# A change to a kernel

A Trainium2 kernel in Tile. Each change is traced through the code before it is run; then its result is given, and at the end why.

## The inputs

The reference program's inputs, by name, type and shape:

~~~text
L0_attn_x: float32 [8, 256, 128]
L0_attn_in_w: float32 [256, 128]
L0_attn_in_b: float32 [256]
L0_attn_conv_w: float32 [256, 1, 4]
L0_attn_conv_b: float32 [256]
L0_attn_xp_w: float32 [32, 256]
L0_attn_xp_b: float32 [32]
L0_attn_out_w: float32 [128, 16]
L0_attn_out_b: float32 [128]
L0_ffn_w1_w: float32 [512, 128]
L0_ffn_w1_s: float32 [512]
L0_ffn_w2_w: float32 [512, 128]
L0_ffn_w2_s: float32 [512]
L0_ffn_h1_w: float32 [512, 512]
L0_ffn_h1_s: float32 [512]
L0_ffn_h2_w: float32 [512, 512]
L0_ffn_h2_s: float32 [512]
L0_ffn_w3_w: float32 [128, 512]
L0_ffn_w3_s: float32 [128]
L1_attn_wq: float32 [128, 1024]
L1_attn_wk: float32 [128, 1024]
L1_attn_wv: float32 [128, 1024]
L1_attn_wo: float32 [1024, 128]
L1_attn_W1: float32 [16, 64, 64]
L1_attn_b1: float32 [16, 1, 64]
L1_attn_theta: float32 [16, 64, 1]
L1_attn_theta_bias: float32 [16, 1, 1]
L1_attn_alpha: float32 [64]
L1_attn_gamma: float32 [16, 1, 64]
L1_attn_beta: float32 [16, 1, 64]
L1_ffn_gate_w: float32 [8, 128]
L1_ffn_gate_b: float32 [8]
L1_ffn_w1: float32 [8, 128, 512]
L1_ffn_b1: float32 [8, 512]
L1_ffn_w2: float32 [8, 512, 128]
L1_ffn_b2: float32 [8, 128]
L1_ffn_sw1: float32 [128, 512]
L1_ffn_sb1: float32 [512]
L1_ffn_sw2: float32 [512, 128]
L1_ffn_sb2: float32 [128]
~~~

## The kernel

This version passes the check below. Parts that the changes do not touch are left out, as marked.

~~~python
from contextlib import ExitStack
import numpy as np
import concourse.bacc as bacc
import concourse.bass as bass
import concourse.tile as tile
from concourse import mybir
from concourse._compat import with_exitstack
from concourse.bass_utils import run_bass_kernel_spmd
from concourse.masks import make_identity
F32 = mybir.dt.float32
AF = mybir.ActivationFunctionType
ALU = mybir.AluOpType
AX = mybir.AxisListType
P = 128
B, S, D = 8, 256, 128
NS = 16
DI = 256
FF = 512
NX = 3 * NS
H, HD, K = 16, 64, 64
HH = H // 2
NCH = S // K
NBP = B // 2
HC = H * HD
E = 8
NE = E + 1
TB = NBP * P
NT = NCH * NBP
NJ = 2 * B * S // P + E - 1
GJ = 3
NG = NJ // GJ
CAP = B * S + P
NXG = E * CAP + (NJ - 2 * B * S // P) * P
ROW = D + 2
SLOTS = (5, 2, 1, 4, 0, 3)
EARLY, ROUTE = 6, 5
AT_SILU, AT_SILU_1, AT_XP = 7, 10, 11
FFN = ((0, 2), (1, 11), (2, 16), (3, 3), (4, 4))
SHARED = ((4, 3), (5, 4), (14, 4), (15, 2), (16, 3))
ROUTED = ((6, 5), (7, 4), (8, 6), (9, 5), (10, 4), (11, 6), (12, 5), (13, 3), (14, 2))
RESULTS = ((15, 2), (16, 4), (17, 2))
C_EW2, C_EB1, C_EB2 = FF, 2 * FF, 2 * FF + 4
NEW = C_EB2 + D
I32 = mybir.dt.int32
C_INB, C_CW, C_CB = 0, 2, 10
C_W1S, C_W2S, C_H1S, C_H2S = 12, 16, 20, 24
C_ALPHA, C_INVK, C_XPB = 28, 29, 30
NCOL = C_XPB + 1
R_B1, R_BE = 0, HC
R_G, R_TH = 0, HC
@with_exitstack
def tile_two_layers(ctx: ExitStack, tc: tile.TileContext, t: dict, out: bass.AP):
    nc = tc.nc
    const = ctx.enter_context(tc.tile_pool(name="const", bufs=1))
    small = ctx.enter_context(tc.tile_pool(name="small", bufs=2))
    ps1 = ctx.enter_context(tc.tile_pool(name="ps1", bufs=4, space=bass.MemoryType.PSUM))
    ps2 = ctx.enter_context(tc.tile_pool(name="ps2", bufs=2, space=bass.MemoryType.PSUM))
    side = {}
    side_ctx = ExitStack()
    side["ffn"] = side_ctx.enter_context(tc.tile_pool(name="ffn", bufs=1, side="right"))
    def bank(name):
        return ps1.tile([P, 512], F32, tag="bank", name=name)
    def two_banks(name):
        return ps2.tile([P, 2, 512], F32, tag="two", name=name)
    def resident(name, shape):
        return const.tile(shape, F32, tag=name, name=name)
    def resident_i(name, shape):
        return const.tile(shape, I32, tag=name, name=name)
    def load(name, shape, pool=const):
        sb = pool.tile(shape, F32, tag=name, name=name)
        nc.sync.dma_start(out=sb, in_=t[name])
        return sb
# ... lines 73 to 75 left out
    nc.gpsimd.memset(neg_half, -0.5)
    block_ones = resident("block_ones", [P, P])
    nc.gpsimd.memset(block_ones, 0.0)
    nc.gpsimd.memset(block_ones[0:64, 0:64], 1.0)
    nc.gpsimd.memset(block_ones[64:128, 64:128], 1.0)
    earlier = resident("earlier", [P, P])
    nc.gpsimd.memset(earlier, 1.0)
# ... lines 83 to 104 left out
    x1 = [resident(f"x1_{n}", [P, NBP, D]) for n in range(NCH)]
    xnT = [resident(f"xnT_{n}", [P, NBP, P]) for n in range(NCH)]
    xg_dram = tc.dram_tile([NXG, ROW], F32, name="xg_dram")
    y_dram = tc.dram_tile([2 * B * S, D], F32, name="y_dram")
    xp_dram = tc.dram_tile([2, NBP, NX, S], F32, name="xp_dram")
    turn = []
    def transfer(**what):
        ins = nc.gpsimd.indirect_dma_start(**what).ins
        tc.add_manual_dep(
            ins, turn[0].name,
            mybir.DependencyInfo(mybir.DependencyClass.NoSync, mybir.DependencyReason.DATA),
            reason="in turn",
        )
        return ins
    def rsqrt(dst, src, scale, eps, width):
        v = small.tile([P, H], F32, tag="rs_v", name="rs_v")
        nc.gpsimd.tensor_scalar(v[:, :width], src, scale, eps, ALU.mult, ALU.add)
        turn[:] = [nc.gpsimd.tensor_tensor(dst, v[:, :width], neg_half[:, :width], ALU.pow).ins]
    pending = []
    def later(f):
        pending.append(f)
    def flush():
        now, pending[:] = pending[:], []
        for f in now:
            f()
    def flush_all():
        while pending:
            flush()
    def ln_stats(src):
        st = small.tile([P, NBP, 6], F32, tag="ln_st", name="ln_st")
        mv = small.tile([P, NBP, 2], F32, tag="ln_mv", name="ln_mv")
        for i in range(NBP):
            nc.vector.bn_stats(st[:, i, :], src[:, i, :])
        for i in range(NBP):
            nc.vector.bn_aggr(mv[:, i, :], st[:, i, :])
        rstd = small.tile([P, NBP], F32, tag="ln_r", name="ln_r")
        rsqrt(rstd, mv[:, :, 1], 1.0, 1e-5, NBP)
        return mv, rstd
    def ln_apply_T(src, stats, xn, dstT):
        mv, rstd = stats
        pt = bank("ln_pt").rearrange("p (i q) -> p i q", i=NBP)
        for i in range(NBP):
            nc.vector.tensor_scalar(
                xn[:, i, :], src[:, i, :], mv[:, i, 0:1], rstd[:, i : i + 1], ALU.subtract, ALU.mult
            )
            nc.tensor.transpose(pt[:, i, :], xn[:, i, :], ident)
        nc.scalar.copy(dstT, pt)
    ffn = side["ffn"]
    nc.sync.dma_start(out=x1[0], in_=t["x"][0])
# ... lines 154 to 157 left out
    def empty_rows(pool):
        rows = pool.tile([P, ROW], F32, tag="empty", name="empty", bufs=1)
        nc.gpsimd.memset(rows, 0.0)
        nc.gpsimd.memset(rows[:, D : D + 1], float(2 * B * S))
        nc.gpsimd.memset(rows[:, D + 1 : ROW], -1.0)
        return rows
# ... lines 164 to 172 left out
    kc = resident("kc", [P, D])
    gw = resident("gw", [P, E + H])
    ready = []
    def scatter(tt, k, rows):
        ins = transfer(
            out=xg_dram,
            out_offset=bass.IndirectOffsetOnAxis(ap=slot[:, tt, k : k + 1], axis=0),
            in_=rows,
            in_offset=None,
        )
        tc.declare_no_dep(ins, group="scatter", reason="distinct rows")
        tc.add_to_no_dep_group("scatter", ins)
    def ffn_steps(n):
        s = {}
        def first(m):
            if m == 0:
                s["g"] = ffn.tile([P, 4, TB], F32, tag="g", name="g", bufs=2)
            ms = slice(m * P, (m + 1) * P)
            p1 = bank("p1")
            nc.tensor.matmul(p1, lhsT=w1[:, ms], rhs=xnT[n], start=True, stop=True)
            p2 = bank("p2")
            nc.tensor.matmul(p2, lhsT=w2[:, ms], rhs=xnT[n], start=True, stop=True)
            gs = ffn.tile([P, TB], F32, tag="gs", name="gs", bufs=2)
            nc.scalar.activation(gs, p1, AF.Silu, scale=cols[:, C_W1S + m : C_W1S + m + 1])
# ... lines 197 to 201 left out
        def hidden(w, c, src, dst, m):
            if m == 0:
                s[dst] = ffn.tile([P, 4, TB], F32, tag="g", name=dst, bufs=2)
            pm = bank("pm")
            for k in range(4):
                nc.tensor.matmul(
                    pm, lhsT=w[:, k, m * P : (m + 1) * P], rhs=s[src][:, k, :],
                    start=(k == 0), stop=(k == 3),
                )
            nc.scalar.activation(s[dst][:, m, :], pm, AF.Gelu, scale=cols[:, c + m : c + m + 1])
        def mix(half):
            if half == 0:
                s["po"] = bank("po0")
            for bp in (2 * half, 2 * half + 1):
                for k in range(4):
                    nc.tensor.matmul(
                        s["po"][:, bp * D : (bp + 1) * D], lhsT=s["g2"][:, k, bp * P : (bp + 1) * P],
                        rhs=w3[:, k, :], start=(bp == 0 and k == 0), stop=False,
                    )
        def join():
            nc.tensor.matmul(
                s["po"], lhsT=ysp[:, n].rearrange("p x k -> p (x k)"),
                rhs=out_w.rearrange("p b d -> p (b d)"), start=False, stop=True,
            )
            later(residual)
        def last():
            mix(1)
            join()
        def residual():
            nc.vector.tensor_tensor(
                x1[n], x1[n], s["po"].rearrange("p (b d) -> p b d", b=NBP), ALU.add
            )
            s["stats"] = ln_stats(x1[n])
            later(norm)
        def norm():
            s["row"] = const.tile([P, NBP, ROW], F32, tag="xn1", name="xn1")
            s["xn"] = s["row"][:, :, 0:D]
            ln_apply_T(x1[n], s["stats"], s["xn"], xnT[n])
            nc.gpsimd.tensor_copy(s["row"][:, :, D], second[:, mine])
            nc.gpsimd.tensor_tensor(x1[n], x1[n], kc[:, None, :].to_broadcast([P, NBP, D]), ALU.add)
            later(gates)
        def gates():
            s["pg"] = bank("pg")[:, : NBP * (E + H)].rearrange("p (b c) -> p b c", b=NBP)
            for bp in range(NBP):
                nc.tensor.matmul(s["pg"][:, bp, :], lhsT=xnT[n][:, bp, :], rhs=gw, start=True, stop=True)
            later(scores)
        def scores():
            sg = small.tile([P, NBP, E + H], F32, tag="sg", name="sg")
            nc.vector.tensor_tensor(
                sg, s["pg"], gb[:, None, :].to_broadcast([P, NBP, E + H]), ALU.add
            )
            nc.scalar.activation(sg, sg, AF.Sigmoid)
            later(lambda: rates(sg))
        def rates(sg):
            nc.vector.tensor_scalar(eta[:, n], sg[:, :, E : E + H], te, None, ALU.mult)
            s["s"] = sg[:, :, 0:E]
            work = const.tile([P, 7, NBP * E], F32, tag="rt", name="rt")
            s["w"] = [work[:, i, :] for i in range(7)]
            choose(0)
            later(lambda: choose(1))
        def t_e(ap):
            return ap.rearrange("p (t e) -> p t e", e=E)
        def e_t(ap):
            return ap.rearrange("p (e t) -> p e t", e=E)
        mine = slice(n * NBP, (n + 1) * NBP)
        def choose(k):
            shape = [P, NBP, E]
            left = t_e(s["w"][2]) if k else s["s"]
            m = wgt[:, mine, k]
            nc.vector.tensor_reduce(m, left, AX.X, ALU.max)
            eq = t_e(s["w"][k])
            nc.vector.tensor_tensor(eq, left, m.unsqueeze(2).to_broadcast(shape), ALU.is_equal)
            nc.vector.tensor_tensor(eq, eq, rank[:, None, :].to_broadcast(shape), ALU.mult)
            mr = small.tile([P, NBP], F32, tag="tk_mr", name="tk_mr") if k else s["row"][:, :, D + 1]
            nc.vector.tensor_reduce(mr, eq, AX.X, ALU.max)
            nc.vector.tensor_tensor(eq, eq, mr.unsqueeze(2).to_broadcast(shape), ALU.is_equal)
            if k == 0:
                nc.vector.scalar_tensor_tensor(t_e(s["w"][2]), eq, -4.0, s["s"], ALU.mult, ALU.add)
            else:
                sel = s["w"][3]
                nc.vector.tensor_tensor(sel, s["w"][0], s["w"][1], ALU.add)
                s["pn"] = bank("pn")[:, : 2 * NBP * E].rearrange("p (a c) -> p a c", a=2)
                nc.tensor.matmul(s["pn"][:, 0, :], lhsT=all_ones, rhs=sel, start=True, stop=True)
                nc.tensor.matmul(s["pn"][:, 1, :], lhsT=earlier, rhs=sel, start=True, stop=True)
                later(find_slots)
        def find_slots():
            cnt, upto = e_t(s["w"][4]), e_t(s["w"][5])
# ... lines 289 to 291 left out
            )
            nc.vector.tensor_tensor(cnt, upto, cnt, ALU.subtract)
            nc.vector.tensor_tensor(cnt, cnt, free.unsqueeze(2).to_broadcast([P, E, NBP]), ALU.add)
            nc.vector.tensor_tensor(free, free, upto[:, :, NBP - 1], ALU.add)
            at = t_e(s["w"][6])
            nc.vector.tensor_tensor(at, cnt.rearrange("p e t -> p t e"), t_e(s["pn"][:, 1, :]), ALU.add)
            slot_f = small.tile([P, NBP, 2], F32, tag="slot_f", name="slot_f")
# ... lines 299 to 302 left out
            nc.vector.tensor_copy(slot[:, mine, :], slot_f)
            for bp in range(NBP):
                for k in range(2):
                    ready.append(lambda bp=bp, k=k: scatter(n * NBP + bp, k, s["row"][:, bp, :]))
        return (
            [lambda m=m: first(m) for m in range(4)]
            + [lambda m=m: hidden(h1w, C_H1S, "g", "g1", m) for m in range(4)]
            + [lambda m=m: hidden(h2w, C_H2S, "g1", "g2", m) for m in range(4)]
            + ([lambda: mix(0), last] if n else [lambda: mix(0), lambda: mix(1), join])
        )
    by_hand = {mybir.EngineType.PE, mybir.EngineType.DVE, mybir.EngineType.Activation, mybir.EngineType.SP}
    with (
        tc.tile_pool(name="l0", bufs=1) as l0, tc.tile_pool(name="l0b", bufs=2) as l0b,
        tc.manual_schedule(engines=by_hand),
    ):
        out_b = l0.tile([P, D], F32, tag="out_b", name="out_b")
# ... lines 319 to 323 left out
        xp_w = l0.tile([P, 2, 64], F32, tag="xp_w", name="xp_w")
# ... lines 325 to 327 left out
        w3s = l0.tile([P, D], F32, tag="w3s", name="w3s")
        nc.sync.dma_start(out=w3s, in_=t["w3s"].partition_broadcast(P))
        out_w = ffn.tile([P, NBP, D], F32, tag="out_w", name="out_w")
        nc.sync.dma_start(out=out_w, in_=t["out_w"])
        nc.sync.dma_start(out=gw[:, 0:E], in_=t["gate_w"])
        nc.sync.dma_start(out=gb, in_=t["gate_b"].partition_broadcast(P))
        wk = load("wk", [P, HC])
        rows_g = l0.tile([P, 2 * HC], F32, tag="rows_g", name="rows_g")
        nc.sync.dma_start(out=rows_g, in_=t["rows_g"].partition_broadcast(P))
        W0 = load("W1", [P, HH, HD])
        rows_b = resident("rows_b", [P, 2 * HC])
        nc.sync.dma_start(out=rows_b, in_=t["rows_b"].partition_broadcast(P))
        wv = load("wv", [P, HC])
        wo = load("wo", [P, HH, D])
        headT = load("headT", [P, 2, HH], l0)
# ... lines 343 to 347 left out
        hp = [l0b.tile([P, B, S + 3], F32, tag="hp", name="hp") for half in range(2)]
        for half in range(2):
            nc.gpsimd.memset(hp[half][:, :, 0:3], 0.0)
        ysp = ffn.tile([P, NCH, 2, K], F32, tag="ysp", name="ysp")
        nc.gpsimd.memset(ysp, 0.0)
        def layernorm0(n, stats):
            xn = l0b.tile([P, NBP, D], F32, tag="ln_xn", name="ln_xn")
            ln_apply_T(x1[n], stats, xn, xnT[n])
            nc.gpsimd.tensor_tensor(
                x1[n], x1[n], out_b[:, None, :].to_broadcast([P, NBP, D]), ALU.add
            )
        hs = []
        def project_in(half):
            for n in range(NCH):
                ph = bank("ph")
                nc.tensor.matmul(
                    ph, lhsT=in_w[:, half * P : (half + 1) * P], rhs=xnT[n], start=True, stop=True
                )
                nc.scalar.activation(
                    hp[half][:, :, 3 + n * K : 3 + (n + 1) * K],
                    ph.rearrange("p (b k) -> p b k", b=B),
                    AF.Identity,
                    bias=cols[:, C_INB + half : C_INB + half + 1],
                )
        def convolve(half):
            hc = l0.tile([P, B, S], F32, tag=f"hc_{half}", name=f"hc_{half}")
            cw = C_CW + 4 * half
            nc.vector.tensor_scalar(
                hc, hp[half][:, :, 3 : 3 + S], cols[:, cw + 3 : cw + 4],
                cols[:, C_CB + half : C_CB + half + 1], ALU.mult, ALU.add,
            )
            for j in range(3):
                ins = nc.vector.scalar_tensor_tensor(
                    hc, hp[half][:, :, j : j + S], cols[:, cw + j : cw + j + 1], hc, ALU.mult, ALU.add
                ).ins
            hs.append(hc)
# ... lines 384 to 404 left out
        def behind_convolution(ins):
            tc.add_manual_dep(
                ins.ins, convolved.name,
                mybir.DependencyInfo(mybir.DependencyClass.Sync, mybir.DependencyReason.DATA),
                reason="memory",
            )
# ... lines 411 to 418 left out
        xpT = l0b.tile([P, B, S + 3], F32, tag="hp", name="xpT")
        for two in range(NBP // 2):
            pxp = bank("pxp").rearrange("p (b s) -> p b s", b=2)
            for half in range(2):
                for i in range(2):
                    b = 2 * (2 * two + i)
                    nc.tensor.matmul(
                        pxp[i * 64 : i * 64 + 64], lhsT=xp_w[:, half, :], rhs=hs[half][:, b : b + 2, :],
                        start=(half == 0), stop=(half == 1),
                    )
            part = xpT[:, 2 * two : 2 * two + 2, 0:S]
            nc.scalar.activation(part, pxp, AF.Identity, bias=cols[:, C_XPB : C_XPB + 1])
            for i in range(2):
                nc.sync.dma_start(
                    out=xp_dram[:, 2 * two + i].rearrange("x r s -> r x s"),
                    in_=part[i * 64 : i * 64 + NX],
                )
        ab = l0.tile([P, 3, S], F32, tag="ab", name="ab")
# ... lines 437 to 449 left out
        th = rows_g[:, R_TH : R_TH + HC]
        nc.vector.tensor_tensor(th, th, wk, ALU.mult)
        nc.vector.tensor_reduce(
            gw[:, E : E + H], th.rearrange("p (h d) -> p h d", h=H), AX.X, ALU.add
        )
        nc.vector.tensor_scalar(
# ... lines 456 to 460 left out
        gam2 = resident("gam2", [P, H, HD])
        behind_convolution(nc.gpsimd.tensor_tensor(wv, wv, wk, ALU.subtract))
        nc.gpsimd.tensor_tensor(wv, wv, rows_g[:, R_G : R_G + HC], ALU.mult)
        behind_convolution(nc.gpsimd.tensor_tensor(gam2, gam, gam, ALU.mult))
        behind_convolution(nc.gpsimd.tensor_tensor(beta, beta, gam, ALU.mult))
        bpad = l0.tile([P, HH, P], F32, tag="bpad", name="bpad")
        behind_convolution(nc.gpsimd.tensor_copy(bpad, headT[:, 1, :].unsqueeze(2).to_broadcast([P, HH, P])))
        B0 = rows_b[:, R_B1 : R_B1 + HC].rearrange("p (h d) -> p h d", h=H)
        def centre(src, groups):
            m = small.tile([P, H], F32, tag="cmean", name="cmean")[:, :groups]
            nc.vector.tensor_reduce(m, src, AX.X, ALU.add)
            nc.vector.tensor_scalar(m, m, 1.0 / HD, None, ALU.mult)
            nc.vector.tensor_tensor(
                src, src, m.unsqueeze(2).to_broadcast([P, groups, HD]), ALU.subtract
            )
        centre(W0, HH)
# ... lines 477 to 481 left out
        ys = l0.tile([P, S], F32, tag="ys", name="ys")
        nc.vector.tensor_tensor_scan(ys, ab[:, 0], ab[:, 1], 0.0, ALU.mult, ALU.add)
        for par in range(2):
            q = slice(par * 64, par * 64 + 64)
            nc.vector.tensor_copy(ysp[q, :, par, :], ys[q, :].rearrange("p (n k) -> p n k", n=NCH))
        for step in steps[12:14]:
# ... lines 488 to 490 left out
        for hp_ in range(HH):
            nc.tensor.matmul(
                pf[:, 0:D], lhsT=wqT[:, hp_, :], rhs=wo[:, hp_, :], start=(hp_ == 0), stop=(hp_ == HH - 1)
            )
        wqo = resident("wqo", [P, D])
        nc.scalar.copy(wqo, pf[:, 0:D])
        pf2 = bank("pf2")[:, 0:D]
        for hp_ in range(HH):
            nc.tensor.matmul(
                pf2, lhsT=bpad[:, hp_, :], rhs=wo[:, hp_, :], start=(hp_ == 0), stop=(hp_ == HH - 1)
            )
# ... lines 502 to 514 left out
    l1 = ctx.enter_context(tc.tile_pool(name="l1", bufs=1, reuse_waits="tile"))
    l1b = ctx.enter_context(tc.tile_pool(name="l1b", bufs=2, reuse_waits="tile"))
    def open_moe():
        side_ctx.close()
        side["moe"] = ctx.enter_context(tc.tile_pool(name="moe", bufs=2, side="right", reuse_waits="tile"))
# ... lines 520 to 523 left out
    def routing_steps():
        r = {}
        def work(name):
            return side["moe"].tile([P, NEW], F32, tag="ew", name=name, bufs=4)
        def constants():
# ... lines 529 to 536 left out
            r["tiles"] = w[:, 100 : 100 + E]
# ... lines 538 to 540 left out
            r["past"] = w[:, 200 : 200 + NJ * E].rearrange("p (j e) -> p j e", e=E)
            r["full"] = w[:, 520 : 520 + E * NT].rearrange("p (e t) -> p e t", e=E)
        def tiles():
            n_tiles, last, past = r["tiles"], r["last"], r["past"]
            nc.vector.tensor_copy(taken, free)
            for e in range(E):
# ... lines 547 to 549 left out
                tc.add_to_no_dep_group("scatter", ins)
            nc.vector.tensor_tensor(last, free, room, ALU.subtract)
            nc.vector.tensor_tensor(
                r["full"], last.unsqueeze(2).to_broadcast([P, E, NT]),
                r["count128"][:, None, :].to_broadcast([P, E, NT]), ALU.is_gt,
            )
            nc.vector.tensor_reduce(n_tiles, r["full"], AX.X, ALU.add)
            nc.vector.tensor_tensor_scan(last, all_ones[:, 0:E], n_tiles, 0.0, ALU.mult, ALU.add)
            nc.vector.tensor_tensor(
# ... lines 559 to 565 left out
        def rows():
            past, first, row = r["past"], r["first"], r["row"]
            nc.vector.tensor_tensor(
                past, past, r["tiles"][:, None, :].to_broadcast([P, NJ, E]), ALU.mult
            )
            nc.vector.tensor_reduce(first, past, AX.X, ALU.add)
            nc.vector.tensor_tensor(first, r["count"], first, ALU.subtract)
            nc.vector.tensor_scalar(first, first, float(P), None, ALU.mult)
            nc.vector.scalar_tensor_tensor(first, row, float(CAP // P), first, ALU.mult, ALU.add)
            nc.vector.tensor_copy(xrow, first)
        def results():
            nc.vector.tensor_scalar(
                tile_rank, r["row"], -1.0 / P, float(E), ALU.mult, ALU.add
            )
            load_first_tiles()
        def weights():
            tot = small.tile([P, NT], F32, tag="tk_tot", name="tk_tot")
            nc.vector.tensor_tensor(tot, wgt[:, :, 0], wgt[:, :, 1], ALU.add)
            nc.vector.tensor_scalar(tot, tot, 1e-6, None, ALU.add)
            nc.vector.reciprocal(tot, tot)
            nc.vector.tensor_tensor(wgt, wgt, tot.unsqueeze(2).to_broadcast([P, NT, 2]), ALU.mult)
        return [constants, tiles, rows, results, weights]
    def shared_steps(n, half):
        held = {}
        pairs = slice(2 * half, 2 * half + 2)
        def first():
            held["hid"] = side["moe"].tile([P, 4, 2 * P], F32, tag="hid", name="hid", bufs=1)
            for i in range(2):
                pm = bank("pm1").rearrange("p (m q) -> p m q", m=2)
                for j in range(2):
                    m = 2 * i + j
                    nc.tensor.matmul(
                        pm[:, j, :], lhsT=shared_w[:, m * P : (m + 1) * P], rhs=xnT[n][:, pairs, :],
                        start=True, stop=True,
                    )
                for j in range(2):
# ... lines 602 to 606 left out
        def second():
            py = bank("py")[:, : 2 * D]
            for i in range(2):
                for m in range(4):
                    nc.tensor.matmul(
                        py[:, i * D : (i + 1) * D], lhsT=held["hid"][:, m, i * P : (i + 1) * P],
                        rhs=shared_w[:, C_EW2 + m * D : C_EW2 + (m + 1) * D],
# ... lines 614 to 623 left out
    def expert_weights(j):
        if j < NJ:
            w = side["moe"].tile([P, NEW], F32, tag="ew", name=f"ew_{j}", bufs=4)
            r = nc.sync.value_load(wrow[0:1, j : j + 1], min_val=0, max_val=E * P)
            nc.sync.dma_start(out=w, in_=t["moe_w"][bass.ds(r, P), :])
            ew[j] = w
    def routed_tokens(g):
        if g < NG:
            xg[g] = side["moe"].tile([P, GJ, ROW], F32, tag="xg", name="xg", bufs=3)
            for i in range(GJ):
                j = g * GJ + i
                r = nc.sync.value_load(xrow[0:1, j : j + 1], min_val=0, max_val=NXG - P)
                nc.sync.dma_start(out=xg[g][:, i, :], in_=xg_dram[bass.ds(r, P), :])
    def routed_tokens_T(g):
        if g < NG:
            pt = bank("pxg")[:, : GJ * P].rearrange("p (j q) -> p j q", j=GJ)
            src = xg.pop(g)
            for j in range(GJ):
                nc.tensor.transpose(pt[:, j, :], src[:, j, 0:D], ident)
            ats[g] = side["moe"].tile([P, GJ], I32, tag="ats", name="ats", bufs=3)
            def places():
                first = small.tile([P, GJ], F32, tag="first", name="first")
                nc.vector.tensor_tensor(
                    first, src[:, :, D + 1], tile_rank[:, g * GJ : (g + 1) * GJ], ALU.is_equal
                )
                nc.vector.scalar_tensor_tensor(
                    ats[g], first, -float(B * S), src[:, :, D], ALU.mult, ALU.add
                )
            later(places)
            xgT[g] = side["moe"].tile([P, GJ, P], F32, tag="xgT", name="xgT")
            nc.scalar.copy(xgT[g], pt)
    def routed_first(j):
        w = ew[j]
        ph = bank("phd")
        hid = side["moe"].tile([P, 4, P], F32, tag="rhid", name="rhid")
        for m in range(4):
            ms = slice(m * P, (m + 1) * P)
            nc.tensor.matmul(
                ph[:, ms], lhsT=w[:, ms], rhs=xgT[j // GJ][:, j % GJ, :], start=True, stop=True
            )
        for m in range(4):
            ms = slice(m * P, (m + 1) * P)
            nc.scalar.activation(
                hid[:, m, :], ph[:, ms], AF.Gelu, bias=w[:, C_EB1 + m : C_EB1 + m + 1]
            )
        hidden[j] = hid
    def routed_second(j):
        w = ew[j]
        hid = hidden.pop(j)
        py = bank("pyr")[:, :D]
        for m in range(4):
            nc.tensor.matmul(
                py, lhsT=hid[:, m, :], rhs=w[:, C_EW2 + m * D : C_EW2 + (m + 1) * D],
                start=(m == 0), stop=(m == 3),
            )
        unsummed.append((j, py))
    def routed_sums():
        for j, py in unsummed:
            g, i = divmod(j, GJ)
            if i == 0:
                ysum[g] = side["moe"].tile([P, GJ, D], F32, tag="ys", name="ys", bufs=3)
            nc.vector.tensor_tensor(ysum[g][:, i, :], py, ew.pop(j)[:, C_EB2:NEW], ALU.add)
            ready.append(lambda g=g, i=i: scatter_results(g, i))
        unsummed.clear()
    def scatter_results(g, i):
        ins = transfer(
            out=y_dram, out_offset=bass.IndirectOffsetOnAxis(ap=ats[g][:, i : i + 1], axis=0),
            in_=ysum[g][:, i, :], in_offset=None, bounds_check=2 * B * S - 1, oob_is_err=False,
        )
        tc.declare_no_dep(ins, group="results", reason="distinct rows")
        tc.add_to_no_dep_group("results", ins)
    def load_first_tiles():
        routed_tokens(0)
        for j in range(3):
            expert_weights(j)
        routed_tokens(1)
# ... lines 700 to 702 left out
            routed_first(0)
        if j % GJ == 0:
            routed_tokens(j // GJ + 2)
        routed_sums()
        expert_weights(j + 3)
        if j % GJ == 1:
            routed_tokens_T(j // GJ + 1)
        if j + 1 < NJ:
            routed_first(j + 1)
        if j < NJ:
            routed_second(j)
    def result_steps(n, k):
        held = {}
        def fetch():
            if n < NCH - 1:
                y = side["moe"].tile([P, NEW], F32, tag="ew", name="yc", bufs=4)[:, 0 : NBP * D]
            else:
                y = side["moe"].tile([P, NBP * D], F32, tag="rhid", name="yc")
            held["y"] = y.rearrange("p (b d) -> p b d", b=NBP)
            row = k * B * S + n * TB
            nc.sync.dma_start(
                out=held["y"], in_=y_dram[row : row + TB, :].rearrange("(b p) d -> p b d", p=P)
            )
        def weigh():
            for bp in range(NBP):
                nc.scalar.activation(
                    held["y"][:, bp, :], held["y"][:, bp, :], AF.Copy,
                    scale=wgt[:, n * NBP + bp, k : k + 1],
                )
        def add():
            nc.vector.tensor_tensor(x1[n], x1[n], held["y"], ALU.add)
        return fetch, weigh, add
    Wst = [l1.tile([P, 2, HH, HD], F32, tag=f"W_{bp}", name=f"W_{bp}") for bp in range(NBP)]
    Bst = [l1.tile([P, H, HD], F32, tag=f"B_{bp}", name=f"B_{bp}") for bp in range(NBP)]
    def heads(ap):
        return ap.rearrange("p (h d) -> p h d", h=H)
    ALL = slice(0, H)
    HALVES = (slice(0, HH), slice(HH, H))
    def pairs_of(heads):
        return slice(heads.start // 2, heads.stop // 2)
    def full(ap):
        return ap.rearrange("p a b -> p (a b)")
    def project(xT, w, name):
        pp = two_banks(name)
        for j in range(2):
            nc.tensor.matmul(pp[:, j, :], lhsT=xT, rhs=w[:, j * 512 : (j + 1) * 512], start=True, stop=True)
        return heads(full(pp))
    def transpose_pairs(src, name, bufs=2, heads=ALL, held=None):
        if held is None:
            held = [
                two_banks(f"p{name}").rearrange("p b (h q) -> p b h q", h=HH),
                l1b.tile([P, HH, P], F32, tag=name, name=name, bufs=bufs),
            ]
        pt, dst = held
        part = pairs_of(heads)
        for hp in range(part.start, part.stop):
            for b in range(2):
                rb = slice(b * 64, b * 64 + 64)
                nc.tensor.transpose(
                    pt[:, b, hp, :], src[rb, 2 * hp : 2 * hp + 2, :].rearrange("p a c -> p (a c)"),
                    ident[rb, rb],
                )
        nc.scalar.copy(dst.rearrange("p h (b q) -> p b h q", b=2)[:, :, part], pt[:, :, part])
        return held
    queries = {}
    def query_pairs(c, h0):
        if c not in queries:
            queries[c] = l1b.tile([P, HH, 2 * P], F32, tag="xqT", name="xqT")
        n, half = divmod(c, 2)
        pq = full(two_banks("pq")).rearrange("p (h q) -> p h q", q=2 * P)
        for i in range(HH // 2):
            nc.tensor.matmul(
                pq[:, i, :], lhsT=wq[:, (h0 + i) * P : (h0 + i + 1) * P],
                rhs=xnT[n][:, 2 * half : 2 * half + 2, :], start=True, stop=True,
            )
        nc.scalar.copy(queries[c][:, h0 : h0 + HH // 2, :], pq)
    def apply_W(xT, t0, W, name, stop=True):
        pz = two_banks(name)
        z4 = pz.rearrange("p a (h d) -> p a h d", h=HH)
        opened = []
        for hp in range(HH):
            for b in range(2):
                for a in range(2):
                    ra, rb = slice(a * 64, a * 64 + 64), slice(b * 64, b * 64 + 64)
                    ins = nc.tensor.matmul(
                        z4[rb, a, hp, :], lhsT=xT[ra, hp, t0 + b * 64 : t0 + b * 64 + 64],
                        rhs=W[ra, hp, :] if W is W0 else W[ra, b, hp, :],
                        start=stop or hp == 0, stop=stop,
                    ).ins
                    if hp == HH - 1:
                        opened.append(ins)
        return z4, opened
    def add_bias(dst, z4, bias):
        by_pair = "p (h a) d -> p h a d"
        nc.vector.tensor_tensor(
            dst.rearrange(by_pair, a=2), z4.rearrange("p a h d -> p h a d"),
            bias.rearrange(by_pair, a=2), ALU.add,
        )
    def per_head(ap):
        return ap.unsqueeze(2).to_broadcast([P, ap.shape[1], HD])
    def square(z, heads=ALL, sq=None):
        if sq is None:
            sq = l1b.tile([P, H, HD], F32, tag="scr", name="sq")
        nc.scalar.activation(sq[:, heads], z[:, heads], AF.Square)
        return sq
    def variance(sq, heads=ALL, v=None):
        if v is None:
            v = small.tile([P, H], F32, tag="var", name="var")
        nc.vector.tensor_reduce(v[:, heads], sq[:, heads], AX.X, ALU.add)
        return v
    def inverse_std(sq):
        v = variance(sq)
        r = small.tile([P, H], F32, tag="rstd", name="rstd")
        rsqrt(r, v, 1.0 / HD, 1e-6, H)
        return r
    class Unit:
        def __init__(self, u):
            self.u = u
            self.n, self.bp = divmod(u, NBP)
            self.opened = []
        def old(self):
            return (W0, B0) if self.n == 0 else (Wst[self.bp], Bst[self.bp])
        def keys(self):
            self.xk = l1b.tile([P, H, HD], F32, tag="xk", name="xk", bufs=3)
            nc.scalar.copy(self.xk, project(xnT[self.n][:, self.bp, :], wk, "pk"))
        def keys_T(self):
            _, self.xkT = transpose_pairs(self.xk, "xkT", bufs=1)
        def queries(self, early):
            if early == (self.n == NCH - 1):
                query_pairs(self.u // 2, HH // 2 * (self.u % 2))
        def project_target(self):
            self.pv = project(xnT[self.n][:, self.bp, :], wv, "pv")
        def target(self):
            self.t = l1b.tile([P, H, HD], F32, tag="u", name="u", bufs=1)
            nc.vector.tensor_tensor(self.t, beta, self.pv, ALU.subtract)
        def apply_keys(self):
            self.z4, _ = apply_W(self.xkT, 0, self.old()[0], "pz")
        def states(self):
            self.xh = l1b.tile([P, H, HD], F32, tag="xh", name="xh")
            add_bias(self.xh, self.z4, self.old()[1])
            self.sq = square(self.xh)
        def states_std(self):
            self.r = inverse_std(self.sq)
        def normalise(self, parts=(ALL,)):
            self.er = small.tile([P, H], F32, tag="er", name="er")
            self.g = l1b.tile([P, H, HD], F32, tag="gx", name="gx")
            self.s12 = small.tile([P, 2, H], F32, tag="s12", name="s12")
            for k in parts:
                xh, g = self.xh[:, k], self.g[:, k]
                nc.vector.tensor_tensor(xh, xh, per_head(self.r[:, k]), ALU.mult)
                if k is parts[0]:
                    nc.vector.tensor_tensor(self.er, self.r, eta[:, self.n, self.bp, :], ALU.mult)
                nc.gpsimd.tensor_tensor(g, xh, gam2[:, k], ALU.mult)
                turn[:] = [nc.gpsimd.tensor_tensor(g, g, self.t[:, k], ALU.add).ins]
        def means(self, k=ALL):
            xh, g, s12 = self.xh[:, k], self.g[:, k], self.s12[:, :, k]
            nc.vector.tensor_reduce(s12[:, 0], g, AX.X, ALU.add)
            scr = l1b.tile([P, H, HD], F32, tag="scr", name="scr")[:, k]
            nc.vector.tensor_tensor(scr, g, xh, ALU.mult)
            nc.vector.tensor_reduce(s12[:, 1], scr, AX.X, ALU.add)
            nc.vector.tensor_tensor(s12, s12, per_hd[:, :, k], ALU.mult)
        def gradient(self, k=ALL):
            xh, g = self.xh[:, k], self.g[:, k]
            nc.vector.tensor_tensor(xh, xh, per_head(self.s12[:, 1, k]), ALU.mult)
            nc.vector.tensor_tensor(g, g, xh, ALU.subtract)
            nc.vector.tensor_tensor(g, g, per_head(self.s12[:, 0, k]), ALU.subtract)
            ins = nc.vector.tensor_tensor(g, g, per_head(self.er[:, k]), ALU.mult).ins
            for before in self.opened:
                tc.add_manual_dep(
                    ins, before.name,
                    mybir.DependencyInfo(mybir.DependencyClass.Sync, mybir.DependencyReason.DATA),
                    reason="one bank",
                )
        def cross(self):
            if self.n < NCH - 1:
                return
            pa = two_banks("pa")
            a4 = pa.rearrange("p a (h q) -> p a h q", h=HH)
            q, t0 = queries[self.u // 2], self.u % 2 * P
            for hp in range(HH):
                for b in range(2):
                    for a in range(2):
                        ra, rb = slice(a * 64, a * 64 + 64), slice(b * 64, b * 64 + 64)
                        nc.tensor.matmul(
                            a4[rb, a, hp, :], lhsT=self.xkT[ra, hp, b * 64 : b * 64 + 64],
                            rhs=q[ra, hp, t0 + b * 64 : t0 + b * 64 + 64], start=True, stop=True,
                        )
            if self.u % 2:
                at = side["moe"].tile([P, HC], F32, tag="at", name="at", bufs=1)
            else:
                at = rows_b[:, R_B1 : R_B1 + HC]
            nc.scalar.activation(at, full(pa), AF.Identity, bias=minus_one, scale=-1.0)
            self.at = at.rearrange("p (a h q) -> p a h q", a=2, h=HH)
        def open_queries(self):
            if self.n == NCH - 1:
                self.z4, self.opened = apply_W(
                    queries[self.u // 2], self.u % 2 * P, Wst[self.bp], "pzq", stop=False
                )
        def steps_of_W(self, k=ALL):
            if self.n == NCH - 1:
                part = pairs_of(k)
                for hp in range(part.start, part.stop):
                    for a in range(2):
                        for b in range(2):
                            rb = slice(b * 64, b * 64 + 64)
                            nc.tensor.matmul(
                                self.z4[rb, a, hp, :], lhsT=self.at[rb, a, hp, :],
                                rhs=self.g[rb, 2 * hp + a, :], start=False, stop=(hp == HH - 1),
                            )
                return
            g = self.g
            self.pw = two_banks("pw")
            w4 = self.pw.rearrange("p b (h d) -> p b h d", h=HH)
            for hp in range(HH):
                for a in range(2):
                    for b in range(2):
                        ra, rb = slice(a * 64, a * 64 + 64), slice(b * 64, b * 64 + 64)
                        nc.tensor.matmul(
                            w4[ra, b, hp, :], lhsT=self.xk[rb, 2 * hp + a, :], rhs=g[rb, 2 * hp + a, :],
                            start=True, stop=True,
                        )
            self.w4 = w4
            self.pb = two_banks("pb")
            for j in range(2):
                nc.tensor.matmul(
                    self.pb[:, j, :], lhsT=block_ones, rhs=full(g[:, j * HH : (j + 1) * HH, :]),
                    start=True, stop=True,
                )
        def update(self):
            if self.n == NCH - 1:
                return
            W, b = self.old()
            if self.n == 0:
                W = W0[:, None].to_broadcast([P, 2, HH, HD])
            nc.vector.tensor_tensor(Wst[self.bp], W, self.w4, ALU.subtract)
            nc.vector.tensor_tensor(Bst[self.bp], b, heads(full(self.pb)), ALU.subtract)
        def apply_queries(self):
            if self.n < NCH - 1:
                self.z4, _ = apply_W(queries[self.u // 2], self.u % 2 * P, Wst[self.bp], "pzq")
        def outputs(self, parts=(ALL,)):
            if parts is HALVES:
                self.o = l1b.tile([P, H, HD], F32, tag="xk", name="o", bufs=3)
            else:
                self.o = l1b.tile([P, H, HD], F32, tag="o", name="o", bufs=1)
            self.sq = None
            for k in parts:
                add_bias(self.o[:, k], self.z4[:, :, pairs_of(k)], Bst[self.bp][:, k])
                self.sq = square(self.o, k, self.sq)
        def outputs_std(self):
            self.r = inverse_std(self.sq)
        def last_tables(self):
            root = small.tile([P, 1], F32, tag="root", name="root", bufs=1)
            nc.scalar.activation(root, self.g[:, H - 1, 0:1], AF.Sqrt, bias=root_eps, scale=0.0)
        def last_std(self):
            v = None
            for k in HALVES:
                v = variance(self.sq, k, v)
            self.r = small.tile([P, H], F32, tag="rstd", name="rstd")
            nc.scalar.activation(self.r, v, AF.Sqrt, scale=1.0 / HD, bias=root_eps)
            nc.vector.reciprocal(self.r, self.r)
        def normalise_outputs(self, k=ALL):
            nc.vector.tensor_tensor(self.o[:, k], self.o[:, k], per_head(self.r[:, k]), ALU.mult)
        def outputs_T(self, k=ALL):
            self.oT = transpose_pairs(self.o, "oT", bufs=1, heads=k, held=getattr(self, "oT", None))
        def open_mix(self):
            self.po = bank("po1")[:, :D]
            nc.tensor.matmul(
                self.po, lhsT=xnT[self.n][:, self.bp, :], rhs=wqo, start=True, stop=False
            )
        def mix_heads(self, k=ALL):
            part = pairs_of(k)
            for hp in range(part.start, part.stop):
                nc.tensor.matmul(
                    self.po, lhsT=self.oT[1][:, hp, :], rhs=wo[:, hp, :], start=False,
                    stop=(hp == HH - 1),
                )
        def residual(self):
            x = x1[self.n][:, self.bp, :]
            nc.vector.tensor_tensor(x, x, self.po, ALU.add)
    units = NCH * NBP
# ... lines 983 to 1001 left out
    live[0].keys_T()
    live[0].queries(early=False)
    live[0].apply_keys()
    for u in range(units - 1):
        new = Unit(u + 1) if u + 1 < units else None
        if new:
            live[u + 1] = new
        z, g, o = live.get(u), live.get(u - 1), live.pop(u - 2, None)
        todo = fill[u]
        def transfers(k):
            for _ in range(min(k, len(ready))):
                ready.pop(0)()
# ... lines 1014 to 1016 left out
        def filler():
            flush()
            for _ in range(slots.pop(0)):
                flush()
                todo.pop(0)()
# ... lines 1022 to 1042 left out
        if new:
            new.queries(early=False)
        if o:
            o.outputs_T()
# ... lines 1047 to 1064 left out
        if u + 2 < units:
            Unit(u + 2).queries(early=True)
        filler()
        if new:
# ... lines 1069 to 1083 left out
    def last_filler(u, k):
        for _ in range(min(k, len(fill[u]))):
            fill[u].pop(0)()
    def get(k):
        for _ in range(min(k, len(results))):
            fetch, weigh, add = results.pop(0)
            fetch()
            weighed.append(weigh)
            added.append(add)
    def weigh(k):
        for _ in range(min(k, len(weighed))):
            weighed.pop(0)()
    def put(k):
        for _ in range(min(k, len(added))):
            added.pop(0)()
# ... lines 1099 to 1175 left out
def _f(a):
    return np.ascontiguousarray(np.asarray(a))
def _by_tile(x):
    return _f(x.reshape(NBP, 2, NCH, K, D).transpose(2, 1, 3, 0, 4).reshape(NCH, P, NBP, D))
def _chunks(v):
    return v.reshape(-1, P).T
def _layouts(i):
# ... lines 1183 to 1190 left out
    out_w = np.zeros((2, NBP, NS, NBP, D), np.float32)
    for bp in range(NBP):
        out_w[:, bp, :, bp] = i[a + "out_w"].T
    out_w = out_w.reshape(P, NBP, D)
    inv_k = (np.float32(1) / np.arange(1, K + 1, dtype=np.float32)).astype(np.float32)
    cols = np.concatenate(
        [
            _chunks(i[a + "in_b"]), conv_w, _chunks(i[a + "conv_b"]),
            _chunks(i[f + "w1_s"]), _chunks(i[f + "w2_s"]), _chunks(i[f + "h1_s"]), _chunks(i[f + "h2_s"]),
            np.tile(i[q + "alpha"], 2)[:, None], np.tile(inv_k, 2)[:, None], xp_b[:, None],
# ... lines 1201 to 1206 left out
    def k_major(w):
        return w.reshape(-1, P, w.shape[-1]).transpose(1, 0, 2)
# ... lines 1209 to 1219 left out
    laid = {
# ... lines 1221 to 1235 left out
        "wq": i[q + "wq"],
        "wk": i[q + "wk"],
        "wv": i[q + "wv"],
        "wo": i[q + "wo"].reshape(HH, P, D).transpose(1, 0, 2),
        "wqT": k_major(i[q + "wq"].T),
# ... lines 1241 to 1246 left out
def kernel(**inputs):
    arrays = _layouts(inputs)
    nc = bacc.Bacc("TRN2", target_bir_lowering=False, num_devices=1)
    t = {
        k: nc.dram_tensor(f"in_{k}", v.shape, mybir.dt.from_np(v.dtype), kind="ExternalInput").ap()
        for k, v in arrays.items()
    }
    out = nc.dram_tensor("out", (NCH, P, NBP, D), F32, kind="ExternalOutput").ap()
# ... lines 1255 to 1260 left out
~~~

## The check

Each version is built for the chip and then run in the instruction-level simulator with its race detector on. The run must end, and the outputs must be finite and agree with the reference within bounds. A version can fail by a data race, a semaphore race, a deadlock, NaN or inf, wrong values, a read of memory that it has not written, or a refusal by the build. The simulator fills memory that was never written with NaN and refuses most reads of bytes that still belong to an earlier tile. Tile gives a tile its slot at its first write; tiles of one tag take their slots in the order in which the code first writes them, while other ready work may be reordered; a deadlock over slots is found when the kernel is built. The race detector takes semaphore waits and drains, with what follows from them, as order. Queue order serves between TensorE's matmuls and transposes, except in the row-tile case below; on another engine it does not order a compute instruction's write after an earlier compute instruction's read, whatever the distance. It also counts as data races, when nothing orders them, two engines on one PSUM bank and 32-partition quadrant, reads included; two matmuls from different row tiles of one tiling mode into one bank and quadrant; and two Pool instructions in which different Q7 cores both read or both write the same 16 partitions, the cores being counted from each operand's start partition. A wait on an engine's compute instruction covers its earlier compute instructions. Most reads of SBUF or PSUM bytes last written under another tensor's name are refused, padding included.

## Change 1, to the kernel above

~~~diff
--- before.py
+++ after.py
@@ -243,7 +243,17 @@
         def gates():
             s["pg"] = bank("pg")[:, : NBP * (E + H)].rearrange("p (b c) -> p b c", b=NBP)
             for bp in range(NBP):
-                nc.tensor.matmul(s["pg"][:, bp, :], lhsT=xnT[n][:, bp, :], rhs=gw, start=True, stop=True)
+                xT, pg = xnT[n][:, bp, :], s["pg"][:, bp, :]
+                if n:
+                    nc.tensor.matmul(pg, lhsT=xT, rhs=gw, start=True, stop=True)
+                    continue
+                same = slice(0, E + HH)
+                nc.tensor.matmul(pg[:, same], lhsT=xT, rhs=gw[:, same], start=True, stop=True)
+                for b in range(2):
+                    nc.tensor.matmul(
+                        pg[b * 64 : b * 64 + 64, E + HH :], lhsT=xT[:, 64 - b * 64 : 128 - b * 64],
+                        rhs=gw[:, E + HH :], start=True, stop=True,
+                    )
             later(scores)
         def scores():
             sg = small.tile([P, NBP, E + H], F32, tag="sg", name="sg")
@@ -742,10 +752,18 @@
         return slice(heads.start // 2, heads.stop // 2)
     def full(ap):
         return ap.rearrange("p a b -> p (a b)")
-    def project(xT, w, name):
+    def project(xT, w, name, turned=False):
         pp = two_banks(name)
         for j in range(2):
-            nc.tensor.matmul(pp[:, j, :], lhsT=xT, rhs=w[:, j * 512 : (j + 1) * 512], start=True, stop=True)
+            wj = w[:, j * 512 : (j + 1) * 512]
+            if turned and j:
+                for b in range(2):
+                    nc.tensor.matmul(
+                        pp[b * 64 : b * 64 + 64, j, :], lhsT=xT[:, 64 - b * 64 : 128 - b * 64], rhs=wj,
+                        start=True, stop=True,
+                    )
+            else:
+                nc.tensor.matmul(pp[:, j, :], lhsT=xT, rhs=wj, start=True, stop=True)
         return heads(full(pp))
     def transpose_pairs(src, name, bufs=2, heads=ALL, held=None):
         if held is None:
@@ -824,14 +842,14 @@
             return (W0, B0) if self.n == 0 else (Wst[self.bp], Bst[self.bp])
         def keys(self):
             self.xk = l1b.tile([P, H, HD], F32, tag="xk", name="xk", bufs=3)
-            nc.scalar.copy(self.xk, project(xnT[self.n][:, self.bp, :], wk, "pk"))
+            nc.scalar.copy(self.xk, project(xnT[self.n][:, self.bp, :], wk, "pk", self.n == 0))
         def keys_T(self):
             _, self.xkT = transpose_pairs(self.xk, "xkT", bufs=1)
         def queries(self, early):
             if early == (self.n == NCH - 1):
                 query_pairs(self.u // 2, HH // 2 * (self.u % 2))
         def project_target(self):
-            self.pv = project(xnT[self.n][:, self.bp, :], wv, "pv")
+            self.pv = project(xnT[self.n][:, self.bp, :], wv, "pv", self.n == 0)
         def target(self):
             self.t = l1b.tile([P, H, HD], F32, tag="u", name="u", bufs=1)
             nc.vector.tensor_tensor(self.t, beta, self.pv, ALU.subtract)
@@ -911,30 +929,40 @@
                             )
                 return
             g = self.g
-            self.pw = two_banks("pw")
-            w4 = self.pw.rearrange("p b (h d) -> p b h d", h=HH)
+            self.pw, self.pb = two_banks("pw"), two_banks("pb")
+            self.w4 = self.pw.rearrange("p b (h d) -> p b h d", h=HH)
             for hp in range(HH):
                 for a in range(2):
                     for b in range(2):
                         ra, rb = slice(a * 64, a * 64 + 64), slice(b * 64, b * 64 + 64)
                         nc.tensor.matmul(
-                            w4[ra, b, hp, :], lhsT=self.xk[rb, 2 * hp + a, :], rhs=g[rb, 2 * hp + a, :],
+                            self.w4[ra, b, hp, :],
+                            lhsT=self.xk[rb, 2 * hp + a, :], rhs=g[rb, 2 * hp + a, :],
                             start=True, stop=True,
                         )
-            self.w4 = w4
-            self.pb = two_banks("pb")
+            self.sums()
+        def sums(self):
             for j in range(2):
-                nc.tensor.matmul(
-                    self.pb[:, j, :], lhsT=block_ones, rhs=full(g[:, j * HH : (j + 1) * HH, :]),
-                    start=True, stop=True,
-                )
+                gj = full(self.g[:, j * HH : (j + 1) * HH, :])
+                if self.n:
+                    nc.tensor.matmul(self.pb[:, j, :], lhsT=block_ones, rhs=gj, start=True, stop=True)
+                    continue
+                for b in range(2):
+                    rb, to = slice(b * 64, b * 64 + 64), b if j == 0 else 1 - b
+                    nc.tensor.matmul(
+                        self.pb[to * 64 : to * 64 + 64, j, :], lhsT=block_ones[rb, rb], rhs=gj[rb],
+                        start=True, stop=True,
+                    )
         def update(self):
             if self.n == NCH - 1:
                 return
             W, b = self.old()
             if self.n == 0:
                 W = W0[:, None].to_broadcast([P, 2, HH, HD])
-            nc.vector.tensor_tensor(Wst[self.bp], W, self.w4, ALU.subtract)
+                for part, w4 in ((slice(0, HH // 2), self.w4), (slice(HH // 2, HH), self.w4[:, ::-1])):
+                    nc.vector.tensor_tensor(Wst[self.bp][:, :, part], W[:, :, part], w4[:, :, part], ALU.subtract)
+            else:
+                nc.vector.tensor_tensor(Wst[self.bp], W, self.w4, ALU.subtract)
             nc.vector.tensor_tensor(Bst[self.bp], b, heads(full(self.pb)), ALU.subtract)
         def apply_queries(self):
             if self.n < NCH - 1:
~~~

### Trace

1. Hunks in order.
- `gates`: for n = 0 the last HH columns of `pg` come from two 64-partition matmuls with token halves swapped. Touches `pg` (tag `bank`), `xnT`, `gw`.
- `project`: flag `turned`; for j = 1 two matmuls into `pp[0:64,1]` and `pp[64:128,1]` with swapped `xT` columns (tag `two`).
- `keys`, `project_target`: pass `turned` when n = 0.
- `steps_of_W`: `pb` declared together with `pw`; new method `sums`; for n = 0, four 64-row matmuls into `pb`.
- `update`: for n = 0, two subtracts, the second reading `self.w4[:, ::-1]`.

2. Meaning of the swap. Partitions 0-63 hold batch b = 0 of the pair, 64-127 hold b = 1. For n = 0, heads 8-15 are turned: partitions 0-63 hold the tokens of batch 1. Is each per-token operand turned alike?
- `xk`: `heads(full(pp))`, bank j = 1 is columns 512-1023, heads 8-15. Turned.
- `pv`, hence `self.t`: same. `beta` and `gam2` derive from rows loaded with `partition_broadcast(P)` as far as printed; the definition of `gam` and `beta` is left out.
- `eta`: `pg[:, bp, E+HH:]` is columns 16-23, heads 8-15. Turned. Columns 0-7 used for routing stay in `same = slice(0, 16)`.
- `te` multiplies `eta` per partition; its making is left out. The printed columns are `np.tile(..., 2)`, equal on both halves.
- `old()` gives `W0, B0` for n = 0; `apply_W` uses `W[ra, hp, :]` with no b index. The turned tokens meet the same weights, so the values agree up to `g`.

3. `gates`, PSUM. `pg` has 24 fp32 per bp, 96 columns, one bank. For bp = 0: columns 0-15 on all partitions, then columns 16-23 on 0-63, then on 64-127. bp = 3: columns 72-87, 88-95. Every matmul is `start=True, stop=True`; clearing bits leaves data in place, and nothing accumulates later. Every byte read by `scores` is written. All three have `lhsT` on partitions 0-127, so one row tile; the two small ones are column tiles on disjoint quadrants. `lhsT` [128,64], `rhs` [128,8], out [64,8]: shapes agree. Queue order covers these.

4. `project` turned. b = 0: out `pp[0:64,1,:]`, `lhsT=xT[:,64:128]`; b = 1: out `pp[64:128,1,:]`, `lhsT=xT[:,0:64]`. N = 512 fills one bank. Contraction is over all 128 partitions, so the row tile is unchanged and queue order holds. Both banks are fully written before the ScalarE copy or the VectorE subtract.

5. `steps_of_W`, `pw`. `w4[ra, b, hp]` takes operands from rows `rb`, so row tile b writes bank b only. For hp ≥ 4 (heads 8-15), bank b holds the gradient of batch 1-b. `update` reads `self.w4[:, ::-1][:, :, 4:8]`, banks reversed: `Wst[:,0,4:8]` gets bank 1, which is batch 0. The values match. The operand is PSUM with start in bank 1 and an outer step of -512 elements, inside one partition; only one PSUM input. `W` broadcast sliced to [128,2,4,64] has a step-0 dim plus 256 contiguous. Whether the builder accepts a negative slice step is not shown, and the Trainium skill does not say for PSUM.

6. Slots of tag `two`. Moving the `pb` declaration does not move its first write, which still follows the `pw` matmuls. With `bufs=2` the order of first writes pw, pb is unchanged, so no new slot cycle arises.

7. `sums`, n = 0, by hand.
- j = 0, b = 0: rows 0-63, to = 0, writes bank 0 partitions 0-63 (quadrants 0, 1).
- j = 0, b = 1: rows 64-127, to = 1, bank 0 partitions 64-127 (quadrants 2, 3).
- j = 1, b = 0: rows 0-63, to = 1, bank 1 partitions 64-127.
- j = 1, b = 1: rows 64-127, to = 0, bank 1 partitions 0-63.
Values: bank 1 partitions 64-127 receive the sum over rows 0-63, which hold batch 1. The un-turning is right, and `Bst` gets correct sums. Within `pb`, each bank × quadrant pair has exactly one writer, so the four matmuls do not collide with each other by the bank × quadrant rule. The unchanged pattern `z4[rb, a, hp]` in the last chunk has the same shape as the j = 0 pair.

8. Does `sums` collide with the earlier occupant of the slot? `pb` reuses the physical banks of a previous `two` tile. Before the change its writer was a full 128-row matmul; it is now a 64×64 tile, the same tiling mode as `apply_W` and `steps_of_W`. A previous occupant such as `pz` had bank a written by row tile a on all quadrants; `pb` bank 0 quadrants 2-3 is now written by row tile 1. The order needed: the slot is released after all accessors of the old tile. The old tile's last access is a VectorE or ScalarE read (`add_bias`, `nc.scalar.copy`, `target`), which waited on the old matmuls. The first `pb` write waits for that read. The Trainium skill, in PSUM — Partial Sum Buffer, states that matmuls start and complete in program order, and that wait precedes all four in the TensorE queue; each write also lands in bytes the reader covered in full. The chain old matmul → reader → new matmul is made of semaphore waits. Closed, provided the old reader's wait covered all old writers, which it needs for its own data.

9. Same question in the other direction. The next occupant of `pb`'s slot waits on `nc.vector.tensor_tensor(Bst[self.bp], b, heads(full(self.pb)), ...)`, which reads both banks on all partitions and waits on the last `sums` matmul. The same chain applies.

10. Downstream of n = 0. `apply_queries` uses `queries` from the unturned `xnT` with `Wst` and `Bst`, both restored to batch order. `outputs` and `mix_heads` use no turned tensor. `means` uses `per_hd`, whose definition is left out. For n ≥ 1 all new branches take the old path. `steps_of_W` callers with `k` are in lines left out; the n < 3 path ignores `k` as before.

11. `update` neighbours on VectorE. The two subtracts write disjoint hp ranges of `Wst[bp]`, both read `pw`; only VectorE reads it, and Tile orders it after the last `pw` matmul. TensorE at that time writes `pb`, a different live tile, hence other banks. Later readers of `Wst` wait on both writes.

12. Weighing. The swap is applied to `xk`, `pv` and `eta` for heads 8-15 and undone in `sums` and `update`, so values hold as far as printed lines show. The riskiest new access is `sums` writing one `pb` bank from two row tiles; it is closed by `pb[to * 64 : to * 64 + 64, j, :]`, which gives each row tile its own quadrants. Remaining doubts are the negative-step PSUM read, which could be refused at build, and a race report on slot reuse. Neither follows from the printed lines. The forecast is a pass.

Verdict before the run: it passes the check (chance of passing: 70 in 100).

### Result

The version passed the check. It also gave the right result on a Trainium2 chip.

## Why change 1 passed

A near version failed with a data race:

~~~text
PsumBankConflict: PSUM bank conflict (core 0): PE WRITE(pw_953) and the earlier PE WRITE(pw_953) both use PSUM bank 7, partitions 0-31, and nothing orders them: the earlier instruction is PE instruction #333 and engine PE is only synchronized with PE instructions through #302. PSUM collision: two Tensor Engine matmuls from different row tiles (stationary operands at SBUF partitions 64 and 0, tiling mode 64x64) write the same PSUM bank quadrant (partitions 0-63 and 0-63) without ordering. The PE array runs different row tiles of one tiling mode concurrently; on trn2 this is NRT error 1004 (PSUM_COLLISION) at 4 or more fp32 columns per matmul and silently wrong sums at 1-2 columns.
[cut]
~~~

From that version to this one:

~~~diff
--- before.py
+++ after.py
@@ -929,18 +929,17 @@
                             )
                 return
-            g, turned = self.g, self.n == 0
+            g = self.g
             self.pw, self.pb = two_banks("pw"), two_banks("pb")
             self.w4 = self.pw.rearrange("p b (h d) -> p b h d", h=HH)
             for hp in range(HH):
-                if hp == HH // 2:
-                    self.sums()
                 for a in range(2):
                     for b in range(2):
                         ra, rb = slice(a * 64, a * 64 + 64), slice(b * 64, b * 64 + 64)
                         nc.tensor.matmul(
-                            self.w4[ra, 1 - b if turned and hp >= HH // 2 else b, hp, :],
+                            self.w4[ra, b, hp, :],
                             lhsT=self.xk[rb, 2 * hp + a, :], rhs=g[rb, 2 * hp + a, :],
                             start=True, stop=True,
                         )
+            self.sums()
         def sums(self):
             for j in range(2):
@@ -961,5 +960,8 @@
             if self.n == 0:
                 W = W0[:, None].to_broadcast([P, 2, HH, HD])
-            nc.vector.tensor_tensor(Wst[self.bp], W, self.w4, ALU.subtract)
+                for part, w4 in ((slice(0, HH // 2), self.w4), (slice(HH // 2, HH), self.w4[:, ::-1])):
+                    nc.vector.tensor_tensor(Wst[self.bp][:, :, part], W[:, :, part], w4[:, :, part], ALU.subtract)
+            else:
+                nc.vector.tensor_tensor(Wst[self.bp], W, self.w4, ALU.subtract)
             nc.vector.tensor_tensor(Bst[self.bp], b, heads(full(self.pb)), ALU.subtract)
         def apply_queries(self):
~~~

The tightest place is `pw` in `steps_of_W` for n = 0. The matmuls there are 64×64 tiles whose row tile is set by `rb`, and each writes 64 fp32 columns. The line `self.w4[ra, b, hp, :]` ties the bank to b, so bank 0 is written only from rows 0-63 and bank 1 only from rows 64-127. The turned heads (hp 4 to 7) are put right afterwards on VectorE, through `self.w4[:, ::-1]` in `update`.

The near version un-turned on TensorE, with the bank index `1 - b if turned and hp >= HH // 2 else b`. Each bank then took hp 0-3 from one row tile and hp 4-7 from the other, on the same partitions `ra`. The message names two writes of `pw_953`, with stationary operands at partitions 64 and 0, both onto partitions 0-63 of bank 7. By that bank index, one of them has hp below 4 and the other hp from 4 up. The `self.sums()` placed between the halves added only TensorE instructions, and queue order does not hold across row tiles of one tiling mode that write one bank and quadrant.

The rule is in the message and in the Trainium skill, PSUM — Partial Sum Buffer: different row tiles of one tiling mode on one bank and quadrant collide when nothing orders them, with error 1004 at four or more columns. The two agree.

The trace in hindsight. The forecast was right. Steps 5 and 7 decided it: "row tile b writes bank b only" is the property the near version broke, though step 12 ranked `sums` as the riskier access.

Steps 2 and 10 rested on left-out lines for `gam`, `beta`, `te`, `per_hd` and the callers of `steps_of_W`. Step 8 assumed that the slot-reuse wait falls on the first `pb` write. The correct values on the chip settle the left-out definitions and the negative-step PSUM read for this kernel. The race detector's silence settles the slot-reuse doubt for the check.

To carry over. When a change alters the bank or partition index of matmuls whose operands sit on 64-row slices, list the writing row tile for every bank and quadrant of the PSUM tile over the whole loop. Two row tiles of one tiling mode on one entry need a semaphore wait or an explicit drain between them, since the matmuls queued in between gave no order here.
